# A change to a kernel

A Trainium2 kernel in Tile for eight cores. Each change is traced through the code before it is run; then its result is given, and at the end why.

## The inputs

From the reference program:

~~~python
kernel_name = 'mk_xattn_ffn_d1_seqx_r4_d8befa'
~~~

The reference program's inputs, by name, type and shape, before any split over the cores:

~~~text
x: bfloat16 [8, 256, 512]
ctx_2048: bfloat16 [8, 256, 512]
L0_xattn_time_decay: bfloat16 [512]
L0_xattn_time_first: bfloat16 [512]
L0_ffn_gate_w: bfloat16 [8, 512]
L0_ffn_w1: bfloat16 [8, 512, 2048]
L0_ffn_b1: bfloat16 [8, 2048]
L0_ffn_w2: bfloat16 [8, 2048, 512]
L0_ffn_b2: bfloat16 [8, 512]
~~~

## The kernel

This version passes the check below.

~~~python
import concourse.bass as bass
import concourse.tile as tile
from concourse import mybir
from concourse.masks import make_identity
from concourse.libnrt import get_dma_mask_from_physical, logical_to_physical_core_id, PhysicalAddress
F32 = mybir.dt.float32
BF16 = mybir.dt.bfloat16
F16 = mybir.dt.float16
U32 = mybir.dt.uint32
ACT = mybir.ActivationFunctionType
ALU = mybir.AluOpType
AX = mybir.AxisListType
EPS = 1e-5
UMAX = 75.0
SHIFT = 38.0
PRE = 3
W1_CHUNKS = [[(3, 2), (5, 3), (8, 4), (12, 4)], [(3, 5), (8, 4), (12, 4)]]
TINY = 1e-12
N_ENG = 8
PIECES = [(0, 0, 256), (1, 256, 256), (0, 256, 256), (1, 0, 128), (1, 128, 128)]
AREAS = [(0, 0, 256, (0,)), (1, 256, 256, (1,)), (0, 256, 256, (2,)), (1, 0, 256, (3, 4))]
def input_shard_spec():
    m = ("core_a", "core_b", "hbm")
    return {"x": (m, None, None), "ctx_2048": (m, None, None)}
def _engines(mask, n):
    bits = [e for e in range(16) if mask >> e & 1][:n]
    assert len(bits) == n
    return sum(1 << e for e in bits)
class Pinned:
    def __init__(self, tc, eng):
        self.tc, self.eng = tc, eng
    def __getattr__(self, name):
        f = getattr(self.eng, name)
        return lambda *a, **k: self.tc.keep_in_program_order(f(*a, **k))
def kernel(tc, ins, outs):
    nc = tc.nc
    x, ctx = ins["x"], ins["ctx_2048"]
    td, tf = ins["L0_xattn_time_decay"], ins["L0_xattn_time_first"]
    gw, w1, b1 = ins["L0_ffn_gate_w"], ins["L0_ffn_w1"], ins["L0_ffn_b1"]
    w2, b2 = ins["L0_ffn_w2"], ins["L0_ffn_b2"]
    out = outs[0]
    with tc.sbuf_pool(name="sb", bufs=1) as sb, tc.sbuf_pool(name="wk", bufs=2) as wk:
        every = sb.tile([1, 8, 8], F32, name="every")
        gat = [sb.tile([128, 8, n], BF16, name=f"gat{i}") for i, (_, _, n, _) in enumerate(AREAS)]
        with tc.collective(
            replica_groups=[list(range(8))],
            shared_outs=[every[:], *[t[:] for t in gat]],
            sems=7,
        ) as cc:
            body(tc, nc, cc, sb, wk, every, gat, x, ctx, td, tf, gw, w1, b1, w2, b2, out)
def body(tc, nc, cc, sb, wk, every, gat, x, ctx, td, tf, gw, w1, b1, w2, b2, out):
    P = 128
    xt = sb.tile([P, 2, 512], BF16, name="xt")
    vt = sb.tile([P, 2, 512], BF16, name="vt")
    tdu = sb.tile([8, P], BF16, name="tdu")
    gwt = sb.tile([8, 512], BF16, name="gwt")
    b1t = sb.tile([P, P], BF16, name="b1t")
    pre = sb.tile([P, 8, 4, PRE * P], BF16, name="pre", tag="pre")
    xv = x[0].rearrange("(a p) c -> p a c", p=P)
    nc.sync.dma_start(out=xt[:, 0], in_=xv[:, 0])
    nc.scalar.dma_start(out=xt[:, 1], in_=xv[:, 1])
    nc.scalar.preload_act_table_set("natural_log_exp_and_others")
    nc.sync.dma_start(out=tdu[0:4, :], in_=td.rearrange("(g p) -> g p", p=P))
    nc.scalar.dma_start(out=tdu[4:8, :], in_=tf.rearrange("(g p) -> g p", p=P))
    nc.sync.dma_start(out=vt[:], in_=ctx[0].rearrange("(a p) c -> p a c", p=P))
    nc.sync.dma_start(out=gwt[:], in_=gw[:, :])
    nc.sync.dma_start(out=b1t[:], in_=b1.rearrange("e (f p) -> (e f) p", p=P))
    for e in range(8):
        nc.sync.dma_start(
            out=pre[:, e], in_=w1[e, :, 0 : PRE * P].rearrange("(kc p) f -> p kc f", p=P)
        )
    V, S, G_, T = (Pinned(tc, e) for e in (nc.vector, nc.scalar, nc.gpsimd, nc.tensor))
    idb = sb.tile([P, P], BF16, name="idb")
    make_identity(nc, idb[:])
    idh = sb.tile([P, P], F16, name="idh")
    V.tensor_copy(idh[:], idb[:])
    eps = sb.tile([P, 1], F32, name="eps")
    V.memset(eps[:], EPS)
    ones = sb.tile([P, P], BF16, name="ones")
    V.memset(ones[:], 1.0)
    h_tok = sb.tile([P, 2, 512], F32, name="h_tok")
    hnT = sb.tile([P, 4, 256], BF16, name="hnT")
    L = sb.tile([P, 2, 8], F32, name="L")
    b1T = sb.tile([P, P], F32, name="b1T")
    sel = sb.tile([1, 8], U32, name="sel")
    with tc.psum_pool(name="ps1", bufs=1) as ps1:
        AB = sb.tile([P, 4, 2, 257], BF16, name="AB")
        G_.memset(AB[:, :, 1, 0:1], TINY)
        st = sb.tile([P, 2, 6], F32, name="st")
        mv = sb.tile([P, 2, 2], F32, name="mv")
        rstd = sb.tile([P, 2], F32, name="rstd")
        xn = sb.tile([P, 2, 512], F16, name="xn")
        xT = ps1.tile([P, 4, 256], BF16, name="xT", tag="xT")
        vT = [ps1.tile([P, 2, 256], BF16, name=f"vT{i}", tag=t) for i, t in enumerate(("vT", "hK1"))]
        xS = sb.tile([P, 4, 256], BF16, name="xS")
        vS = sb.tile([P, 4, 256], BF16, name="vS")
        tdT = ps1.tile([P, 8], BF16, name="tdT", tag="hL")
        for a in range(2):
            for g in range(4):
                T.transpose(xT[:, g, a * P : (a + 1) * P], xt[:, a, g * P : (g + 1) * P], idb[:])
        T.transpose(tdT[:], tdu[:], idb[0:8, 0:8])
        def v_in(i):
            for g in range(2):
                for a in range(2):
                    c = (2 * i + g) * P
                    T.transpose(vT[i][:, g, a * P : (a + 1) * P], vt[:, a, c : c + P], idb[:])
        def norm(a, g):
            c = slice(g * 256, g * 256 + 256)
            V.tensor_scalar(
                xn[:, a, c], xt[:, a, c], mv[:, a, 0:1], rstd[:, a : a + 1], ALU.subtract, ALU.mult
            )
        kT = [ps1.tile([P, 256], F16, name=f"kT{g}", tag=f"kT{g}")[:] for g in range(2)]
        k23 = ps1.tile([P, 2, 256], F16, name="k23", tag="hK0")
        kT.extend((k23[:, 0], k23[:, 1]))
        def k_in(g, a):
            T.transpose(kT[g][:, a * P : (a + 1) * P], xn[:, a, g * P : (g + 1) * P], idh[:])
        par = sb.tile([P, 4], F32, name="par")
        eu = sb.tile([P, 4], F32, name="eu")
        dec = sb.tile([P, 4], F32, name="dec")
        for a in range(2):
            V.bn_stats(st[:, a], xt[:, a])
            if a == 1:
                V.tensor_scalar(par[:], tdT[:, 4:8], -UMAX, UMAX, ALU.max, ALU.min)
                S.activation(eu[:], par[:], ACT.Exp)
            V.bn_aggr(mv[:, a], st[:, a])
            S.activation(rstd[:, a : a + 1], mv[:, a, 1:2], ACT.Ln, bias=eps[:])
            if a == 1:
                S.activation(dec[:], tdT[:, 0:4], ACT.Exp)
            S.activation(rstd[:, a : a + 1], rstd[:, a : a + 1], ACT.Exp, scale=-0.5)
        S.activation(dec[:], dec[:], ACT.Exp, scale=-1.0)
        v_in(0)
        norm(0, 0)
        k_in(0, 0)
        k_in(1, 0)
        norm(0, 1)
        norm(1, 0)
        k_in(2, 0)
        k_in(3, 0)
        k_in(0, 1)
        k_in(1, 1)
        v_in(1)
        ru = sb.tile([P, 4], F32, name="ru")
        V.tensor_scalar(ru[:], par[:], 0.0, None, ALU.max)
        V.tensor_copy(xS[:, 0:2], xT[:, 0:2])
        nmr = sb.tile([P, 1], F32, name="nmr")
        D = [sb.tile([P, P], BF16, name=f"D{g}") for g in range(4)]
        for g in range(4):
            G_.tensor_scalar(D[g][:], idb[:], eu[:, g : g + 1], None, ALU.mult)
            if g == 0:
                G_.tensor_scalar(nmr[:], mv[:, 1, 0:1], rstd[:, 1:2], -1.0, ALU.mult, ALU.mult)
        S.copy(vS[:, 0], vT[0][:, 0])
        S.activation(
            xn[:, 1, 256:512], xt[:, 1, 256:512], ACT.Identity, bias=nmr[:], scale=rstd[:, 1:2]
        )
        S.copy(vS[:, 1], vT[0][:, 1])
        yT = sb.tile([P, 4, 256], BF16, name="yT")
        gT = sb.tile([P, 4, 16], BF16, name="gT")
        st2 = sb.tile([P, 2, 2, 6], F32, name="st2")
        M = sb.tile([P, 4], F32, name="M")
        bia = sb.tile([P, 4], F32, name="bia")
        F1 = sb.tile([P, 4, 256], BF16, name="F1")
        t1 = sb.tile([P, 4, 256], BF16, name="t1")
        nS = sb.tile([P, 3, 256], BF16, name="nS")
        r = sb.tile([P, 4, 256], BF16, name="r")
        lden = sb.tile([P, 4, 256], F32, name="lden")
        def early(n, tag):
            e = ps1.tile([P, 512], F32, name="early", tag=tag)
            for _ in range(n):
                T.matmul(e[:], idb[:], xt[:, 0], start=True, stop=True)
        def k_max(g):
            V.reduce_max(M[:, g : g + 1], kT[g], axis=AX.X, negate=True)
        def k_bias(g, n=1):
            V.scalar_tensor_tensor(
                bia[:, g : g + n], M[:, g : g + n], SHIFT, ru[:, g : g + n], ALU.add, ALU.subtract
            )
        def k_exp(g):
            S.activation(F1[:, g], kT[g], ACT.Exp, bias=bia[:, g : g + 1])
            G_.tensor_tensor(t1[:, g], F1[:, g], vS[:, g], ALU.mult)
        def scan(g, i, src):
            V.tensor_tensor_scan(
                AB[:, g, i, 1:257], dec[:, g : g + 1].to_broadcast([P, 256]), src[:, g], 0.0, ALU.mult, ALU.add
            )
        def sum2(dst, g, i, src):
            T.matmul(dst[:], idb[:], AB[:, g, i, 0:256], start=True, stop=False)
            T.matmul(dst[:], D[g][:], src[:, g], start=False, stop=True)
        def den(g):
            d = ps1.tile([P, 256], F32, name=f"den{g}", tag=("hK1", "hL")[g % 2])
            sum2(d, g, 1, F1)
            S.activation(lden[:, g], d[:], ACT.Ln)
        def inv(g):
            S.activation(r[:, g], lden[:, g], ACT.Exp, scale=-1.0)
        def num(g):
            n = ps1.tile([P, 256], F32, name=f"num{g}", tag=("m1", "vT")[g % 2])
            sum2(n, g, 0, t1)
            return n
        def y_pool(g, n):
            S.copy(nS[:, g], n[:])
            inv(g)
            G_.tensor_tensor(yT[:, g], nS[:, g], r[:, g], ALU.mult)
        def logit(src, g, first=False, last=False, halves=(0, 1)):
            for a in halves:
                T.matmul(
                    ST[:, a], src[:, g, a * P : (a + 1) * P], gT[:, g],
                    start=(first and a == 0), stop=(last and a == 1),
                )
        def h_add(g, halves=(0, 1)):
            for a in halves:
                T.matmul(
                    (hK, hX)[g // 2][a][:, g % 2 * P : (g % 2 + 1) * P],
                    yT[:, g, a * P : (a + 1) * P], idb[:], start=False, stop=(g % 2 == 1),
                )
        def x_part(i, a, tag):
            h = ps1.tile([P, 256], F32, name=f"h{i}{a}", tag=f"{tag}{a}")
            T.matmul(h[:], idb[:], xt[:, a, i * 256 : (i + 1) * 256], start=True, stop=False)
            return h
        def early(n, tag):
            e = ps1.tile([P, 512], F32, name="early", tag=tag)
            for _ in range(n):
                T.matmul(e[:], idb[:], xt[:, 0], start=True, stop=True)
        k_in(2, 1)
        k_in(3, 1)
        gP = ps1.tile([P, 4, 8], BF16, name="gP", tag="m1")
        for g in range(4):
            T.transpose(gP[:, g], gwt[:, g * P : (g + 1) * P], idb[0:8, 0:8])
        early(2, "hL")
        gTb = sb.tile([P, 4, 8], BF16, name="gTb")
        k_max(0)
        k_bias(0)
        k_max(1)
        V.reduce_max(M[:, 2:4], k23[:], axis=AX.X, negate=True)
        k_bias(1)
        k_exp(0)
        S.copy(gTb[:], gP[:])
        S.copy(vS[:, 2:4], vT[1][:])
        G_.tensor_scalar(AB[:, :, 0, 0:1], vS[:, :, 0:1], TINY, None, ALU.mult)
        k_exp(1)
        gm = ps1.tile([P, 8], F32, name="gm", tag="m1")
        for g in range(4):
            T.matmul(gm[:], ones[:], gTb[:, g], start=(g == 0), stop=(g == 3))
        b1P = ps1.tile([P, P], BF16, name="b1P", tag="hL")
        T.transpose(b1P[:], b1t[:], idb[:])
        early(1, "hK1")
        scan(0, 1, F1)
        k_bias(2, 2)
        gmS = sb.tile([P, 1, 8], F32, name="gmS")
        g32 = sb.tile([P, 4, 8], F32, name="g32")
        S.mul(gmS[:, 0], gm[:], 1.0 / 512)
        S.copy(b1T[:], b1P[:])
        G_.tensor_tensor(g32[:], gTb[:], gmS[:].to_broadcast([P, 4, 8]), ALU.subtract)
        k_exp(2)
        k_exp(3)
        den(0)
        scan(0, 0, t1)
        n0 = num(0)
        y_pool(0, n0)
        scan(1, 1, F1)
        den(1)
        scan(1, 0, t1)
        n1 = num(1)
        y_pool(1, n1)
        G_.tensor_copy(gT[:, :, 0:8], g32[:])
        G_.tensor_tensor(gT[:, :, 8:16], g32[:], gT[:, :, 0:8], ALU.subtract)
        scan(2, 1, F1)
        den(2)
        hX = [x_part(1, 0, "kT"), x_part(1, 1, "kT")]
        hK = [x_part(0, 0, "hK")]
        scan(3, 1, F1)
        inv(2)
        den(3)
        inv(3)
        scan(2, 0, t1)
        n2 = num(2)
        hK.append(x_part(0, 1, "hK"))
        S.copy(xS[:, 2:4], xT[:, 2:4])
        h_add(0)
        scan(3, 0, t1)
        h_add(1)
        n3 = num(3)
        V.tensor_tensor(yT[:, 2], n2[:], r[:, 2], ALU.mult)
        V.bn_stats(st2[:, 0, 0], hK[0][:])
        ST = ps1.tile([P, 2, 16], F32, name="ST", tag="hL")
        for g in range(2):
            logit(xS, g, first=(g == 0))
            logit(yT, g)
        h_add(2)
        for a in range(2):
            c = slice(a * P, (a + 1) * P)
            V.tensor_tensor(yT[:, 3, c], n3[:, c], r[:, 3, c], ALU.mult)
            h_add(3, (a,))
        V.bn_stats(st2[:, 1, 0], hK[1][:])
        S.copy(h_tok[:, 0, 0:256], hK[0][:])
        for g in range(2, 4):
            logit(xS, g)
            logit(yT, g, last=(g == 3))
        for a in range(2):
            V.bn_stats(st2[:, a, 1], hX[a][:])
        warm = ps1.tile([P, PRE * P], F32, name="warm", tag="xT")
        def spin(e):
            T.matmul(warm[:], idb[:], pre[:, e, 0, :], start=True, stop=True)
        mv2 = sb.tile([P, 2, 2], F32, name="mv2")
        rs2 = sb.tile([P, 2], F32, name="rs2")
        stS = sb.tile([P, 2, 16], F32, name="stS")
        S.copy(stS[:], ST[:])
        S.copy(h_tok[:, 0, 256:512], hX[0][:])
        Lr = sb.tile([P, 2, 8], F32, name="Lr")
        G_.tensor_tensor(Lr[:], stS[:, :, 0:8], stS[:, :, 8:16], ALU.add)
        for a in range(2):
            V.bn_aggr(mv2[:, a], st2[:, a])
        S.activation(rs2[:], mv2[:, :, 1], ACT.Ln, bias=eps[:])
        S.activation(rs2[:], rs2[:], ACT.Exp, scale=-0.5)
        ls = ps1.tile([1, 8], F32, name="ls", tag="m1")
        for a in range(2):
            T.matmul(ls[:], rs2[:, a : a + 1], Lr[:, a], start=(a == 0), stop=(a == 1))
        for a in range(2):
            G_.tensor_scalar(L[:, a], Lr[:, a], rs2[:, a : a + 1], None, ALU.mult)
        hn = sb.tile([P, 2, 512], BF16, name="hn")
        def hn_part(c):
            V.tensor_scalar(
                hn[:, 0, c * 256 : (c + 1) * 256], h_tok[:, 0, c * 256 : (c + 1) * 256], mv2[:, 0, 0:1], rs2[:, 0:1],
                ALU.subtract, ALU.mult,
            )
        nmr2 = sb.tile([P, 1], F32, name="nmr2")
        V.scalar_tensor_tensor(nmr2[:], mv2[:, 1, 0:1], -1.0, rs2[:, 1:2], ALU.mult, ALU.mult)
        mine = sb.tile([1, 8], F32, name="mine")
        V.tensor_copy(mine[:], ls[:])
        for c in range(2):
            hn_part(c)
            S.activation(
                hn[:, 1, c * 256 : (c + 1) * 256], (hK, hX)[c][1][:], ACT.Identity, bias=nmr2[:], scale=rs2[:, 1:2]
            )
        inc = cc.remote_dma_broadcast_einops(
            every[:], mine[:], remote_sem=cc.sems[0], repeat="R p f -> S p R f", local_sem=cc.sems[6]
        )
        cc.wait_inc(
            cc.sems[6], nc.gpsimd.remote_dma_broadcast_local_sem_inc,
            acquire_for_writing=[mine[:]], block_collective=True,
        )
        cc.wait_inc(cc.sems[0], inc, acquire=[every[:]])
        hnP = [ps1.tile([P, 2, 256], BF16, name=f"hnP{i}", tag=t) for i, t in enumerate(("vT", "m1"))]
        for e in range(8):
            T.matmul(warm[:, 0:96], idb[:], pre[:, e, 0, 0:96], start=True, stop=True)
        for i in range(2):
            for a in range(2):
                for g in range(2):
                    c = (2 * i + g) * P
                    T.transpose(hnP[i][:, g, a * P : (a + 1) * P], hn[:, a, c : c + P], idb[:])
        S.copy(hnT[:, 0:2], hnP[0][:])
        for c in range(2):
            S.copy(h_tok[:, 1, c * 256 : (c + 1) * 256], (hK, hX)[c][1][:])
        S.preload_act_table_set("gelu_apprx_tanh_and_others")
        tot = sb.tile([1, 8], F32, name="tot")
        V.reduce_sum(tot[:], every[:].rearrange("p s e -> p e s"), axis=AX.X)
        top = sb.tile([1, 8], F32, name="top")
        V.max(top[:], tot[:])
        V.max_index(sel[:], top[:], tot[:])
        V.tensor_copy(hnT[:, 2:4], hnP[1][:])
        w1s = [
            [sb.tile([P, 4, n * P], BF16, name=f"w1s{k}{c}") for c, (_, n) in enumerate(W1_CHUNKS[k])]
            for k in range(2)
        ]
        w2s = [sb.tile([P, 16, 512], BF16, name=f"w2s{k}") for k in range(2)]
        es, ep, ev = [], [], []
        def load_w1(k, c):
            f0, n = W1_CHUNKS[k][c]
            nc.sync.dma_start(
                out=w1s[k][c][:],
                in_=w1[bass.ds(es[k], 1), :, f0 * P : (f0 + n) * P].rearrange(
                    "o (kc p) f -> p (o kc) f", p=P
                ),
            )
        def load_w2(k, c):
            nc.sync.dma_start(
                out=w2s[k][:, c * 4 : (c + 1) * 4],
                in_=w2[bass.ds(es[k], 1), c * 512 : (c + 1) * 512, :].rearrange(
                    "o (f p) d -> p (o f) d", p=P
                ),
            )
        def experts(engine):
            _, v = nc.values_load_multi_w_load_instructions(
                sel[0:1, 0:2], engines=[engine], min_val=0, max_val=7,
                skip_runtime_bounds_check_because="max_index over 8 values is below 8",
            )
            return v
        es.extend(experts(mybir.EngineType.SP))
        b2r = sb.tile([1, 2, 512], BF16, name="b2r")
        load_w1(0, 0)
        for k in range(2):
            nc.sync.dma_start(out=b2r[:, k], in_=b2[bass.ds(es[k], 1), :])
        for k in range(2):
            for c in range(1 - k, len(W1_CHUNKS[k])):
                load_w1(k, c)
        b2s = sb.tile([P, 2, 512], BF16, name="b2s")
        for c in range(4):
            load_w2(0, c)
        for c in range(4):
            load_w2(1, c)
        ev.extend(experts(mybir.EngineType.DVE))
        b1sel = sb.tile([P, 2, 16], F32, name="b1sel")
        for k in range(2):
            nc.vector.tensor_copy(b1sel[:, k], b1T[:, bass.ds(ev[k] * 16, 16)])
        dl = sb.tile([P, 2, 1], F32, name="dl")
        nc.vector.tensor_copy(dl[:], L[:, :, bass.ds(ev[0], 1)])
        nc.vector.tensor_tensor(dl[:], dl[:], L[:, :, bass.ds(ev[1], 1)], ALU.subtract)
        rw = sb.tile([P, 2, 2], F32, name="rw")
        G = [sb.tile([P, 16, 256], BF16, name=f"G{k}") for k in range(2)]
        SA = [sb.tile([P, 4, 8, P], BF16, name=f"SA{k}") for k in range(2)]
        SB = [sb.tile([P, 4, 8, 256], BF16, name=f"SB{k}", tag=("pre", "SB")[k]) for k in range(2)]
        acc = h_tok
        blocks = []
        def mm1(k, ft):
            ps = ps1.tile([P, 256], F32, name="hps", tag=("hL", "vT", "m1", "xT")[len(blocks) % 4])
            blocks.append((k, ft))
            for kc in range(4):
                if ft < PRE:
                    w = pre[:, bass.ds(ep[k], 1), kc, ft * P : (ft + 1) * P].rearrange("p o f -> p (o f)")
                else:
                    c = max(i for i, (f0, _) in enumerate(W1_CHUNKS[k]) if f0 <= ft)
                    f = ft - W1_CHUNKS[k][c][0]
                    w = w1s[k][c][:, kc, f * P : (f + 1) * P]
                T.matmul(ps[:], w, hnT[:, kc], start=(kc == 0), stop=(kc == 3))
            nc.scalar.activation(
                G[k][:, ft], ps[:], ACT.Gelu_apprx_tanh, bias=b1sel[:, k, ft : ft + 1]
            )
        def A(k, a, i):
            return G[k][:, 8 * i : 8 * i + 8, a * P : (a + 1) * P]
        def B(k, i, c):
            return w2s[k][:, 8 * i : 8 * i + 8, c * 256 : (c + 1) * 256]
        def sa(k, i, eng, r=slice(0, 8)):
            x, y, op = (
                (A(k, 1, 0), A(k, 1, 1), ALU.add),
                (SA[k][:, 0], A(k, 0, 0), ALU.subtract),
                (A(k, 0, 0), A(k, 1, 0), ALU.subtract),
                (A(k, 0, 1), SA[k][:, 1], ALU.subtract),
            )[i - 1]
            eng.tensor_tensor(SA[k][:, i - 1, r], x[:, r], y[:, r], op)
        def sb_(k, i, eng, r=slice(0, 8)):
            x, y = (
                (B(k, 0, 1), B(k, 0, 0)),
                (B(k, 1, 1), SB[k][:, 0]),
                (B(k, 1, 1), B(k, 0, 1)),
                (B(k, 1, 0), SB[k][:, 1]),
            )[i - 1]
            eng.tensor_tensor(SB[k][:, i - 1, r], x[:, r], y[:, r], ALU.subtract)
        banks = {}
        free = ["hK0", "hK1", "kT0", "kT1", "hL", "vT", "m1", "xT"]
        def pr(k, i, c0=0, n=256):
            if (k, i) not in banks:
                free.append(free.pop(0))
                banks[k, i] = ps1.tile([P, 256], F32, name=f"pr{k}{i}", tag=free[-1])
            return banks[k, i][:, c0 : c0 + n]
        def prod(k, i, c0=0, n=256):
            l, r = {
                1: (A(k, 0, 0), B(k, 0, 0)),
                2: (A(k, 0, 1), B(k, 1, 0)),
                5: (SA[k][:, 0], SB[k][:, 0]),
                6: (SA[k][:, 1], SB[k][:, 1]),
                7: (SA[k][:, 2], SB[k][:, 2]),
                3: (SA[k][:, 3], B(k, 1, 1)),
                4: (A(k, 1, 1), SB[k][:, 3]),
            }[i]
            for f in range(8):
                T.matmul(pr(k, i, c0, n), l[:, f], r[:, f, c0 : c0 + n], start=(f == 0), stop=(f == 7))
        def part(a, c0, n=256):
            return acc[:, a, c0 : c0 + n]
        def add(k, src, a, c0, o=None):
            dst = part(a, c0, src.shape[-1])
            V.scalar_tensor_tensor(dst if o is None else o, src, rw[:, k, a : a + 1], dst, ALU.mult, ALU.add)
        def add_far(k, src, a, c0):
            t = wk.tile([P, 256], F32, name="far", tag="far", bufs=4)
            S.activation(t[:], src, ACT.Copy, scale=rw[:, k, a : a + 1])
            G_.tensor_tensor(part(a, c0), part(a, c0), t[:], ALU.add)
        p1 = [sb.tile([P, 256], F32, name=f"p1{k}") for k in range(2)]
        u2 = [sb.tile([P, 256], F32, name=f"u2{k}") for k in range(2)]
        u3 = [sb.tile([P, 256], F32, name=f"u3{k}") for k in range(2)]
        ov = out.rearrange("r (a p) c -> a p r c", a=2)
        o_area = [sb.tile([P, n], BF16, name=f"o{j}") for j, (_, _, n, _) in enumerate(AREAS)]
        def final(i, src):
            a, c0, n = PIECES[i]
            j = next(j for j, q in enumerate(AREAS) if i in q[3])
            a0, d0 = AREAS[j][1:3]
            o = o_area[j][:, c0 - a0 : c0 - a0 + n]
            add(1, src, a, c0, o)
            for arm in tc.SwitchCoreId([mybir.EngineType.Pool, mybir.EngineType.SP, mybir.EngineType.Activation]):
                rank = arm.logical % 8
                if rank == 0:
                    if i != AREAS[j][3][-1]:
                        continue
                    for q in AREAS[j][3]:
                        cc.wait_inc(cc.sems[1 + q], 7 * N_ENG, acquire=[gat[j][:]])
                    nc.scalar.dma_start(out=ov[a, :, 0, a0 : a0 + d0], in_=o_area[j][:])
                    nc.sync.dma_start(out=ov[a, :, 1:8, a0 : a0 + d0], in_=gat[j][:, 1:8])
                else:
                    me = int(arm) % 128
                    to = logical_to_physical_core_id(arm.logical - rank, arm.node_id_4, trn_type="TRN2")
                    pa = PhysicalAddress.from_phys(to, node_id=arm.node_id_4)
                    cc.remote_dma(
                        gat[j][:, rank, c0 - a0 : c0 - a0 + n],
                        o,
                        remote_sem=cc.sems[1 + i],
                        pid=pa.pnc,
                        routing_id=pa.rid,
                        dma_engine_mask=_engines(get_dma_mask_from_physical(me, to), N_ENG),
                    )
        ep.extend(experts(mybir.EngineType.PE))
        for k in range(2):
            for ft in range(PRE):
                mm1(k, ft)
        for ft in range(PRE, 16):
            mm1(0, ft)
        nc.scalar.activation(rw[:, 0, :], dl[:, :, 0], ACT.Tanh, scale=0.5)
        nc.scalar.activation(rw[:, 1, :], dl[:, :, 0], ACT.Tanh, scale=-0.5)
        nc.vector.tensor_scalar(rw[:], rw[:], 0.5, 0.5, ALU.mult, ALU.add)
        G_.partition_broadcast(b2s[:], b2r[:])
        for a in range(2):
            for k in range(2):
                V.scalar_tensor_tensor(
                    acc[:, a], b2s[:, k], rw[:, k, a : a + 1], acc[:, a], ALU.mult, ALU.add,
                )
        for i in (3, 1, 2, 4):
            sa(0, i, V)
        lo, hi = slice(0, 4), slice(4, 8)
        for ft in range(PRE, 16):
            mm1(1, ft)
            if ft == 7:
                sa(1, 3, G_)
            if ft == 11:
                sa(1, 1, G_, lo)
        sa(1, 1, G_, hi)
        sa(1, 2, G_)
        sa(1, 4, G_)
        sb_(0, 1, V)
        prod(0, 1)
        S.copy(p1[0][:], pr(0, 1))
        add_far(0, pr(0, 1), 0, 0)
        prod(0, 2)
        add_far(0, pr(0, 2), 0, 0)
        sb_(0, 2, V, lo)
        sb_(0, 2, V, hi)
        prod(0, 5)
        add_far(0, pr(0, 5), 0, 256)
        add_far(0, pr(0, 5), 1, 256)
        sb_(0, 3, V)
        prod(0, 6)
        V.tensor_tensor(u2[0][:], pr(0, 6), p1[0][:], ALU.add)
        prod(0, 7)
        sb_(0, 4, G_)
        V.tensor_tensor(u3[0][:], pr(0, 7), u2[0][:], ALU.add)
        prod(0, 3)
        sb_(1, 1, V)
        add(0, u2[0][:], 0, 256)
        add(0, pr(0, 3), 0, 256)
        prod(1, 1)
        S.copy(p1[1][:], pr(1, 1))
        prod(1, 2)
        sb_(1, 2, V, lo)
        add(1, pr(1, 1), 0, 0)
        add(0, u3[0][:], 1, 256)
        sb_(1, 2, V, hi)
        prod(1, 5)
        final(0, pr(1, 2))
        sb_(1, 3, V)
        prod(1, 6)
        add(1, pr(1, 5), 1, 256)
        add(1, pr(1, 5), 0, 256)
        V.tensor_tensor(u2[1][:], pr(1, 6), p1[1][:], ALU.add)
        prod(1, 7)
        V.tensor_tensor(u3[1][:], pr(1, 7), u2[1][:], ALU.add)
        final(1, u3[1][:])
        prod(1, 3)
        sb_(1, 4, V)
        add(1, u2[1][:], 0, 256)
        final(2, pr(1, 3))
        prod(0, 4)
        add(0, u3[0][:], 1, 0)
        add(1, u3[1][:], 1, 0)
        add(0, pr(0, 4), 1, 0)
        prod(1, 4, 0, P)
        final(3, pr(1, 4, 0, P))
        prod(1, 4, P, P)
        final(4, pr(1, 4, P, P))
~~~

## The check

Each version is built for the chip and then run in the instruction-level simulator with its race detector on. The run must end, and the outputs must be finite and agree with the reference within bounds. A version can fail by a data race, a semaphore race, a deadlock, NaN or inf, wrong values, a read of memory that it has not written, or a refusal by the build. The simulator fills memory that was never written with NaN and refuses most reads of bytes that still belong to an earlier tile. Tile gives a tile its slot at its first write; tiles of one tag take their slots in the order in which the code first writes them, while other ready work may be reordered; a deadlock over slots is found when the kernel is built. The race detector takes semaphore waits and drains, with what follows from them, as order. Queue order serves between TensorE's matmuls and transposes, except in the row-tile case below; on another engine it does not order a compute instruction's write after an earlier compute instruction's read, whatever the distance. It also counts as data races, when nothing orders them, two engines on one PSUM bank and 32-partition quadrant, reads included; two matmuls from different row tiles of one tiling mode into one bank and quadrant; and two Pool instructions in which different Q7 cores both read or both write the same 16 partitions, the cores being counted from each operand's start partition. A wait on an engine's compute instruction covers its earlier compute instructions. Most reads of SBUF or PSUM bytes last written under another tensor's name are refused, padding included.

## Change 1, to the kernel above

~~~diff
--- before.py
+++ after.py
@@ -382,13 +382,13 @@
             )
             return v
         es.extend(experts(mybir.EngineType.SP))
-        b2r = sb.tile([1, 2, 512], BF16, name="b2r")
-        load_w1(0, 0)
+        b2r = sb.tile([P, 2, 512], BF16, name="b2r")
+        for c in range(len(W1_CHUNKS[0])):
+            load_w1(0, c)
         for k in range(2):
-            nc.sync.dma_start(out=b2r[:, k], in_=b2[bass.ds(es[k], 1), :])
-        for k in range(2):
-            for c in range(1 - k, len(W1_CHUNKS[k])):
-                load_w1(k, c)
+            nc.sync.dma_start(out=b2r[0:P:32, k], in_=b2[bass.ds(es[k], 1), :].to_broadcast([4, 512]))
+        for c in range(len(W1_CHUNKS[1])):
+            load_w1(1, c)
         b2s = sb.tile([P, 2, 512], BF16, name="b2s")
         for c in range(4):
             load_w2(0, c)
@@ -403,8 +403,8 @@
         nc.vector.tensor_tensor(dl[:], dl[:], L[:, :, bass.ds(ev[1], 1)], ALU.subtract)
         rw = sb.tile([P, 2, 2], F32, name="rw")
         G = [sb.tile([P, 16, 256], BF16, name=f"G{k}") for k in range(2)]
-        SA = [sb.tile([P, 4, 8, P], BF16, name=f"SA{k}") for k in range(2)]
-        SB = [sb.tile([P, 4, 8, 256], BF16, name=f"SB{k}", tag=("pre", "SB")[k]) for k in range(2)]
+        SA = [sb.tile([P, 4, 4, 2, P], BF16, name=f"SA{k}") for k in range(2)]
+        SB = [sb.tile([P, 4, 4, 2, 256], BF16, name=f"SB{k}", tag=("pre", "SB")[k]) for k in range(2)]
         acc = h_tok
         blocks = []
         def mm1(k, ft):
@@ -422,33 +422,37 @@
                 G[k][:, ft], ps[:], ACT.Gelu_apprx_tanh, bias=b1sel[:, k, ft : ft + 1]
             )
         def A(k, a, i):
-            return G[k][:, 8 * i : 8 * i + 8, a * P : (a + 1) * P]
+            return G[k].rearrange("p (c i j) t -> p c i j t", i=2, j=2)[:, :, i, :, a * P : (a + 1) * P]
         def B(k, i, c):
-            return w2s[k][:, 8 * i : 8 * i + 8, c * 256 : (c + 1) * 256]
-        def sa(k, i, eng, r=slice(0, 8)):
+            return w2s[k].rearrange("p (c i j) d -> p c i j d", i=2, j=2)[:, :, i, :, c * 256 : (c + 1) * 256]
+        def sa(k, i, eng, c=slice(0, 4)):
             x, y, op = (
                 (A(k, 1, 0), A(k, 1, 1), ALU.add),
                 (SA[k][:, 0], A(k, 0, 0), ALU.subtract),
                 (A(k, 0, 0), A(k, 1, 0), ALU.subtract),
                 (A(k, 0, 1), SA[k][:, 1], ALU.subtract),
             )[i - 1]
-            eng.tensor_tensor(SA[k][:, i - 1, r], x[:, r], y[:, r], op)
-        def sb_(k, i, eng, r=slice(0, 8)):
+            eng.tensor_tensor(SA[k][:, i - 1, c], x[:, c], y[:, c], op)
+        def sb_(k, i, c):
             x, y = (
                 (B(k, 0, 1), B(k, 0, 0)),
                 (B(k, 1, 1), SB[k][:, 0]),
                 (B(k, 1, 1), B(k, 0, 1)),
                 (B(k, 1, 0), SB[k][:, 1]),
             )[i - 1]
-            eng.tensor_tensor(SB[k][:, i - 1, r], x[:, r], y[:, r], ALU.subtract)
+            V.tensor_tensor(SB[k][:, i - 1, c], x[:, c], y[:, c], ALU.subtract)
+        def sums_b(k, c):
+            for i in (1, 3, 2, 4):
+                sb_(k, i, c)
         banks = {}
         free = ["hK0", "hK1", "kT0", "kT1", "hL", "vT", "m1", "xT"]
-        def pr(k, i, c0=0, n=256):
+        def pr(k, i):
             if (k, i) not in banks:
                 free.append(free.pop(0))
                 banks[k, i] = ps1.tile([P, 256], F32, name=f"pr{k}{i}", tag=free[-1])
-            return banks[k, i][:, c0 : c0 + n]
-        def prod(k, i, c0=0, n=256):
+            return banks[k, i]
+        def prod(k, i, cs=range(4), cols=slice(0, 256), dst=None):
+            dst = pr(k, i) if dst is None else dst
             l, r = {
                 1: (A(k, 0, 0), B(k, 0, 0)),
                 2: (A(k, 0, 1), B(k, 1, 0)),
@@ -458,17 +462,25 @@
                 3: (SA[k][:, 3], B(k, 1, 1)),
                 4: (A(k, 1, 1), SB[k][:, 3]),
             }[i]
-            for f in range(8):
-                T.matmul(pr(k, i, c0, n), l[:, f], r[:, f, c0 : c0 + n], start=(f == 0), stop=(f == 7))
+            for c in cs:
+                for f in range(2):
+                    T.matmul(
+                        dst[:], l[:, c, f], r[:, c, f, cols], start=(c == 0 and f == 0), stop=(c == 3 and f == 1)
+                    )
         def part(a, c0, n=256):
             return acc[:, a, c0 : c0 + n]
         def add(k, src, a, c0, o=None):
             dst = part(a, c0, src.shape[-1])
             V.scalar_tensor_tensor(dst if o is None else o, src, rw[:, k, a : a + 1], dst, ALU.mult, ALU.add)
+        def far(src, scale=None):
+            t = wk.tile([P, 256], F32, name="far", tag="far", bufs=4)
+            if scale is None:
+                S.copy(t[:], src)
+            else:
+                S.activation(t[:], src, ACT.Copy, scale=scale)
+            return t[:]
         def add_far(k, src, a, c0):
-            t = wk.tile([P, 256], F32, name="far", tag="far", bufs=4)
-            S.activation(t[:], src, ACT.Copy, scale=rw[:, k, a : a + 1])
-            G_.tensor_tensor(part(a, c0), part(a, c0), t[:], ALU.add)
+            G_.tensor_tensor(part(a, c0), part(a, c0), far(src, rw[:, k, a : a + 1]), ALU.add)
         p1 = [sb.tile([P, 256], F32, name=f"p1{k}") for k in range(2)]
         u2 = [sb.tile([P, 256], F32, name=f"u2{k}") for k in range(2)]
         u3 = [sb.tile([P, 256], F32, name=f"u3{k}") for k in range(2)]
@@ -510,7 +522,8 @@
         nc.scalar.activation(rw[:, 0, :], dl[:, :, 0], ACT.Tanh, scale=0.5)
         nc.scalar.activation(rw[:, 1, :], dl[:, :, 0], ACT.Tanh, scale=-0.5)
         nc.vector.tensor_scalar(rw[:], rw[:], 0.5, 0.5, ALU.mult, ALU.add)
-        G_.partition_broadcast(b2s[:], b2r[:])
+        for k in range(2):
+            V.stream_shuffle(b2s[:, k], b2r[:, k], [0] * 32)
         for a in range(2):
             for k in range(2):
                 V.scalar_tensor_tensor(
@@ -518,63 +531,62 @@
                 )
         for i in (3, 1, 2, 4):
             sa(0, i, V)
-        lo, hi = slice(0, 4), slice(4, 8)
         for ft in range(PRE, 16):
             mm1(1, ft)
-            if ft == 7:
-                sa(1, 3, G_)
-            if ft == 11:
-                sa(1, 1, G_, lo)
-        sa(1, 1, G_, hi)
-        sa(1, 2, G_)
-        sa(1, 4, G_)
-        sb_(0, 1, V)
-        prod(0, 1)
-        S.copy(p1[0][:], pr(0, 1))
-        add_far(0, pr(0, 1), 0, 0)
-        prod(0, 2)
-        add_far(0, pr(0, 2), 0, 0)
-        sb_(0, 2, V, lo)
-        sb_(0, 2, V, hi)
+            if ft % 4 == 3:
+                for i in (3, 1, 2, 4):
+                    sa(1, i, G_, ft // 4)
+        for c in range(4):
+            sums_b(0, c)
+        prod(0, 1, range(3))
+        prod(0, 2, range(3))
+        prod(0, 1, (3,))
+        prod(0, 2, (3,))
+        S.copy(p1[0][:], pr(0, 1)[:])
+        add_far(0, pr(0, 1)[:], 0, 0)
+        add_far(0, pr(0, 2)[:], 0, 0)
+        sums_b(1, 0)
         prod(0, 5)
-        add_far(0, pr(0, 5), 0, 256)
-        add_far(0, pr(0, 5), 1, 256)
-        sb_(0, 3, V)
+        add_far(0, pr(0, 5)[:], 0, 256)
+        add_far(0, pr(0, 5)[:], 1, 256)
         prod(0, 6)
-        V.tensor_tensor(u2[0][:], pr(0, 6), p1[0][:], ALU.add)
+        G_.tensor_tensor(u2[0][:], far(pr(0, 6)[:]), p1[0][:], ALU.add)
         prod(0, 7)
-        sb_(0, 4, G_)
-        V.tensor_tensor(u3[0][:], pr(0, 7), u2[0][:], ALU.add)
+        add_far(0, u2[0][:], 0, 256)
+        G_.tensor_tensor(u3[0][:], far(pr(0, 7)[:]), u2[0][:], ALU.add)
+        sums_b(1, 1)
         prod(0, 3)
-        sb_(1, 1, V)
-        add(0, u2[0][:], 0, 256)
-        add(0, pr(0, 3), 0, 256)
-        prod(1, 1)
-        S.copy(p1[1][:], pr(1, 1))
-        prod(1, 2)
-        sb_(1, 2, V, lo)
-        add(1, pr(1, 1), 0, 0)
-        add(0, u3[0][:], 1, 256)
-        sb_(1, 2, V, hi)
+        add_far(0, pr(0, 3)[:], 0, 256)
+        prod(1, 1, range(3))
+        prod(1, 2, range(3))
+        sums_b(1, 2)
+        prod(1, 1, (3,))
+        prod(1, 2, (3,))
+        sb_(1, 1, 3)
+        S.copy(p1[1][:], pr(1, 1)[:])
+        add_far(0, u3[0][:], 1, 0)
+        add_far(0, u3[0][:], 1, 256)
+        for i in (3, 2):
+            sb_(1, i, 3)
+        add(1, pr(1, 1)[:], 0, 0)
+        final(0, pr(1, 2)[:])
+        sb_(1, 4, 3)
         prod(1, 5)
-        final(0, pr(1, 2))
-        sb_(1, 3, V)
+        add(1, pr(1, 5)[:], 1, 256)
+        add(1, pr(1, 5)[:], 0, 256)
         prod(1, 6)
-        add(1, pr(1, 5), 1, 256)
-        add(1, pr(1, 5), 0, 256)
-        V.tensor_tensor(u2[1][:], pr(1, 6), p1[1][:], ALU.add)
+        V.tensor_tensor(u2[1][:], pr(1, 6)[:], p1[1][:], ALU.add)
+        add(1, u2[1][:], 0, 256)
         prod(1, 7)
-        V.tensor_tensor(u3[1][:], pr(1, 7), u2[1][:], ALU.add)
+        V.tensor_tensor(u3[1][:], pr(1, 7)[:], u2[1][:], ALU.add)
         final(1, u3[1][:])
+        add(1, u3[1][:], 1, 0)
         prod(1, 3)
-        sb_(1, 4, V)
-        add(1, u2[1][:], 0, 256)
-        final(2, pr(1, 3))
+        final(2, pr(1, 3)[:])
         prod(0, 4)
-        add(0, u3[0][:], 1, 0)
-        add(1, u3[1][:], 1, 0)
-        add(0, pr(0, 4), 1, 0)
-        prod(1, 4, 0, P)
-        final(3, pr(1, 4, 0, P))
-        prod(1, 4, P, P)
-        final(4, pr(1, 4, P, P))
+        add(0, pr(0, 4)[:], 1, 0)
+        for i in range(2):
+            free.append(free.pop(0))
+            last = ps1.tile([P, P], F32, name=f"last{i}", tag=free[-1])
+            prod(1, 4, cols=slice(i * P, (i + 1) * P), dst=last)
+            final(3 + i, last[:])
~~~

### Trace

1. The diff, in order.
 - Loads: `b2r` grows from [1, 2, 512] to [P, 2, 512]. All four `load_w1(0, c)` come first, then two `b2` loads into `b2r[0:P:32, k]` from a 4-row broadcast, then `load_w1(1, c)`.
 - `SA`, `SB`: the axis of 8 becomes 4 by 2.
 - `A`, `B`: the half index i now picks ft = 4c+2i+j.
 - `sa`, `sb_`: sliced by c; new `sums_b`.
 - `pr` returns the tile; `prod` gains `cs`, `cols`, `dst`.
 - New `far`, over the tag "far" with bufs=4.
 - `G_.partition_broadcast` becomes two `V.stream_shuffle`.
 - The tail is reordered. Some sums move from V to S plus Pool, and `last0`, `last1` take PSUM tags.

2. Weight loads. The old order issued (0,0), then (0,1..3) and (1,0..2); the new one issues the same seven chunks. `range(len(W1_CHUNKS[1]))` is 0..2. Each goes to its own `w1s` tile, so no slot wait is added. Closed.

3. Space. `b2r` is 2*512*2 = 2048 bytes per partition either way, since a one-partition tile reserves the same bytes on every partition. `SA` stays 4*8*128*2 = 8192 and `SB` 16384. No growth.

4. Are the regrouped contraction halves consistent? `A(k,a,0)` takes ft 0,1,4,5,8,9,12,13 and `B(k,0,c)` takes the same f of `w2s`, where f is `c*4 + f` of the load, matching row f*128+p. `A(.,.,1)` and `B(.,1,.)` take 2,3,6,7 and so on. Both sides split identically, so the block products still sum over all 16. Operand shapes: `sa(0, i, V)` uses [P,4,2,128], three free dims with element steps 1024, 256, 1. The Trainium skill's page on VectorE operands and state describes three 3-D patterns for this form, and partitions are counted apart from the step pairs. With an integer c the operands are [P,2,128] or [P,2,256]. Legal.

5. Are `sa(1, ...)` inputs ready? At ft=3, c=0 reads G[1] ft 0..3; ft 0..2 came from the earlier PRE loop. At ft=7, c=1; at ft=15, c=3 reads 12..15. Order 3,1,2,4: sum 2 reads `SA[:,0]` and sum 4 reads `SA[:,1]`, each already made for that c. All operands start at partition 0, so of `SA[1]` a Pool core reads only what it wrote. Closed.

6. `sums_b` makes `SB` rows 0, 2, 1, 3 for one c. `prod(0, 5)` needs all c of `SB[0][:,0]`, written by the four calls before it. For k=1, c=0,1,2 are made by calls and c=3 by `sb_(1,1,3)`, then 3, 2, then `sb_(1,4,3)`, all before `prod(1, 5)`. `SB[0]` shares tag "pre" with `pre`, whose last readers are `mm1(1, 0..2)`; they need nothing from `SB[0]`, so its first write on V can get the slot.

7. PSUM tags by first `prod`: (0,1) hK0, (0,2) hK1, (0,5) kT0, (0,6) kT1, (0,7) hL, (0,3) vT, (1,1) m1, (1,2) xT, (1,5) hK0, (1,6) hK1, (1,7) kT0, (1,3) kT1, (0,4) hL, last0 vT, last1 m1. Does any reuse precede its old tile's last reader? hK0 is read by `p1[0]` and `add_far` before `prod(1,5)`; kT1 by `far` before `prod(1,3)`; vT by `add_far(0, pr(0, 3)...)` before last0; m1 by `p1[1]` and `add` before last1. None does. Interleaved groups (0,1)/(0,2) and (1,1)/(1,2) sit in different banks, so `start=(c == 0 and f == 0)` clears bits only in its own, as the Trainium skill's PSUM page gives the zero region.

8. Could "far" deadlock? S writes ten tiles in order: pr01, pr02, pr05 twice, pr06, u2, pr07, pr03, u3, u3. Pool consumes them in that order except that tile 6 needs `u2[0]`, which Pool makes from tile 5. Tile 5 waits for Pool's use of tile 1, which needs only S and `acc`. The chain moves forward. Pool reads only SBUF here, so its lack of PSUM access is respected.

9. Sums by region. (0,0): p1, p2 of both k, with `final(0)` last. (0,256): p5, u2, p3 of k=0; p5, u2 of k=1; `final(2)` adds p3. (1,256): p5, u3 of k=0; p5 of k=1; `final(1)` adds u3. (1,0): u3 of k=0, u3 of k=1, p4 of k=0; `last0` and `last1` finish 128 columns each. Same terms as before, all ahead of each `final`.

10. The bias path. `nc.sync.dma_start(out=b2r[0:P:32, k], ...)` writes partitions 0, 32, 64, 96 only, 1024 bytes for each k. Dim 0 stepping 32 rows is a DMA partition step, not a later dim. `V.stream_shuffle(b2s[:, k], b2r[:, k], [0] * 32)` then takes `b2r[:, k]`: [128, 512]. Who writes partitions 1..31, 33..63, 65..95, 97..127 of `b2r`? The old code wrote and read one partition. In the new code no memset names `b2r`, and its tag is its own, so no earlier tile fills it. 124 of 128 input partitions are never written.

11. Does the mask close that? With [0]*32 every output lane takes lane 0 of its quadrant, so `b2s` would hold correct finite values, and step 9 would stay right. The operand nevertheless covers all 128 partitions, and VectorE streams each lane into the reshape block before selection. The Trainium skill does not say that unselected lanes are skipped. The check counts a read of memory that was not written as a failure, and the simulator has NaN there. Values would survive only if the simulator looks at the selected lanes alone or does not object to unused NaN.

12. Weighing. Slots, PSUM groups, tile order and the algebra close by steps 4 to 9. The remaining fault is the shuffle's input, which meets unwritten bytes on every schedule. The forecast is a refused read of never-written memory at the first `stream_shuffle`; the way past it is that the mask selects only partitions 0, 32, 64, 96.

Verdict before the run: it reads memory that it has not written, or goes out of bounds (chance of passing: 37 in 100).

### Result

The version read memory that it had not written, or went out of bounds.

~~~text
concourse.bass_interp.WorkerFailure: Worker process crashed during simulation: 1 (exit code 1), 2 (exit code 1), 3 (exit code 1), 4 (exit code 1), 5 (exit code 1), 6 (exit code 1), 7 (exit code 1), 8 (exit code 1)
Worker 1 raised RuntimeError: Attempt to read data for sbuf tensor b2r_432 (id: 73) accessed memory that's partially uninitialized
(The other workers' errors are in this exception's `raised`, and on stderr.)
~~~

## Trying a fix

Step 10 found this. Worker 1's partly uninitialized b2r_432 is the shuffle input `b2r[:, k]`, of which the DMA wrote only partitions 0, 32, 64 and 96. A repair must initialize the other 124. An early Pool memset does so and keeps the four-row load and the shuffle.

~~~diff
--- before.py
+++ after.py
@@ -79,4 +79,6 @@
     ones = sb.tile([P, P], BF16, name="ones")
     V.memset(ones[:], 1.0)
+    b2r = sb.tile([P, 2, 512], BF16, name="b2r")
+    G_.memset(b2r[:], 0.0)
     h_tok = sb.tile([P, 2, 512], F32, name="h_tok")
     hnT = sb.tile([P, 4, 256], BF16, name="hnT")
@@ -383,5 +385,4 @@
             return v
         es.extend(experts(mybir.EngineType.SP))
-        b2r = sb.tile([P, 2, 512], BF16, name="b2r")
         for c in range(len(W1_CHUNKS[0])):
             load_w1(0, c)
~~~

The memset writes every byte that either shuffle reads, and Tile makes both bias loads wait for it before they replace four rows. It needs no input, so it adds no cycle of waits, and `b2r` keeps its 2048 bytes per partition. The main risk is a fault after the shuffle that the crash hid, in the reordered tail or its `far` slots. Steps 7 to 9 find the slots and sums consistent, so a pass is likely. Chance of passing: 86 in 100.

The patched version passed the check.

The run confirms that the refusal is gone and that the reordered tail, its `far` slots and the outputs pass; the patched version was not run on a chip. The memset gives the 124 partitions defined bytes, but the mask discards them, so it quiets the check while the results stay the same. It makes both `b2` loads wait for a Pool write. Loading `b2r` on all 128 partitions would also mend it. Initializing the other 124 is not the only way: `partition_broadcast` from one loaded row, as before the change, never reads them.

## Why change 1 failed

The rule comes from the check: most reads of memory that was never written fail, and the run shows that it counts the shuffle's whole input operand, whichever lanes `[0] * 32` keeps. Before the change `b2r` was one partition, fully loaded, and `partition_broadcast` read just that row. By the mask the stale lanes would be discarded, so likely only the checker objects; this was not run on a chip.

The trace in hindsight. The forecast was right, and by the real cause. Step 10 decided it, and its count of written and unwritten partitions holds. Step 11's doubt, whether the simulator "looks at the selected lanes alone", is settled by the run: it refuses the whole operand.

One step is incomplete. Step 8 rightly says that "tile 6 needs `u2[0]`, which Pool makes from tile 5", but it gives this as the only such case. Tiles 9 and 10 need `u3[0]` in the same way, which Pool makes from tile 7. Pool's order is kept throughout, so the conclusion that the chain moves forward still holds, and the patched version passed.

To carry over. When a one-row broadcast is replaced by a shuffle over all partitions, compare the partitions the loads write with the whole input operand, not with the lanes the mask selects.
